# A change to a kernel

A Trainium2 kernel in raw Bass. Each change is traced through the code before it is run; then its result is given, and at the end why.

## The inputs

The reference program's inputs, by name, type and shape:

~~~text
L0_attn_x: float32 [2, 1024, 128]
L0_attn_W_kv_down: float32 [128, 128]
L0_attn_W_k_up: float32 [128, 128]
L0_attn_W_v_up: float32 [128, 128]
L0_attn_W_q: float32 [128, 128]
L0_attn_W_q_rope: float32 [128, 32]
L0_attn_W_k_rope: float32 [128, 32]
L0_attn_W_o: float32 [128, 128]
L0_ffn_gate_W: float32 [8, 128]
L0_ffn_w1_e: float32 [8, 128, 512]
L0_ffn_w3_e: float32 [8, 128, 512]
L0_ffn_w2_e: float32 [8, 512, 128]
L0_ffn_w1_s: float32 [8, 128, 64]
L0_ffn_w3_s: float32 [8, 128, 64]
L0_ffn_w2_s: float32 [8, 64, 128]
L1_attn_in_w: float32 [128, 512]
L1_attn_conv_w: float32 [256, 1, 4]
L1_attn_conv_b: float32 [256]
L1_attn_x_proj_w: float32 [256, 96]
L1_attn_dt_w: float32 [64, 256]
L1_attn_dt_b: float32 [256]
L1_attn_A_log: float32 [256, 16]
L1_attn_D: float32 [256]
L1_attn_out_w: float32 [256, 128]
L1_attn_norm_w: float32 [128]
L1_ffn_k0: bool [256, 512]
L1_ffn_k1: bool [512, 512]
L1_ffn_k2: bool [512, 128]
L1_ffn_s0: float32 []
L1_ffn_s1: float32 []
L1_ffn_s2: float32 []
~~~

## The kernel

This version passes the check below. Parts that the changes do not touch are left out, as marked.

~~~python
from contextlib import ExitStack, contextmanager
import concourse.bass as bass
from concourse import mybir
F32 = mybir.dt.float32
F32R = mybir.dt.float32r
BF16 = mybir.dt.bfloat16
U8 = mybir.dt.uint8
ALU = mybir.AluOpType
ACT = mybir.ActivationFunctionType
AX = mybir.AxisListType
P = 128
B, T, D = 2, 1024, 128
NT = T // P
NC = T // 512
# ... lines 15 to 18 left out
E, F, NS = 8, 512, 8
NF = F // P
DI, DS, DTR = 256, 16, 64
NHALF = DI // P
EPS = 1e-5
# ... lines 24 to 37 left out
def bits(ap):
    return ap.bitcast(F32)
@contextmanager
def stage(nc, of, *names):
    if of not in SEMAPHORES:
        SEMAPHORES[of] = {n: nc.alloc_semaphore(f"{of}_{n}") for n in names}
    sems = SEMAPHORES[of]
    with nc.Block() as block:
        yield block, sems
    for q in sems.values():
        nc.sync.sem_clear(q)
# ... lines 49 to 51 left out
def tile(s, bank, k):
    return s.ps[:, bank + k // 4, P * (k % 4):P * (k % 4 + 1)]
def tiles_of(s, bank, c):
    return s.ps[:, bank + c, :].rearrange("p (k d) -> p k d", d=D)
def half_of(x, c):
    return x[:, NT // NC * c:NT // NC * (c + 1), :]
def over_heads(rows, heads=GH):
    return rows[:, :].rearrange("p (o t) -> p o t", o=1).broadcast_to([ROPE_ROWS, heads, T])
def unit_width(c, kt):
    q0 = max(512 * c, P * kt)
    return q0, 512 * (c + 1) - q0
def allocate(nc, ctx):
    def sb(name, shape, dt=F32):
        return ctx.enter_context(nc.sbuf_tensor(name, shape, dt))
    s = Tensors()
    s.sb = sb
    s.ps = ctx.enter_context(nc.psum_tensor("banks", [P, 8, 512], F32))
    s.ident = sb("ident", [P, P])
    s.ident_b = sb("ident_b", [P, P], BF16)
    s.mask = sb("mask", [P, P])
    s.mask_b = sb("mask_b", [P, P], BF16)
    s.x = sb("x", [P, NT, D])
    s.xT = sb("xT", [P, T])
    s.stat = sb("stat", [P, NT, 6])
    s.mv = sb("mv", [P, NT, 2])
# ... lines 77 to 82 stand in the diff
    sb = s.sb
    s.head_rows = sb("head_rows", [P, NT, P])
    s.w = {}
    for n in ("W_q", "W_kv_down", "W_k_up", "W_v_up", "W_o"):
        s.w[n] = sb(n, [P, P])
    s.w_rot = sb("w_rot", [P, 2, 2, 3, DR])
    s.gate_dram = nc.dram_tensor("gate_rows", [E, T], F32, kind="Internal").ap()
    s.first_weights = nc.alloc_semaphore("first_weights")
    s.late_loaded = nc.alloc_semaphore("late_loaded")
    s.gate_wT = sb("gate_wT", [P, E])
    s.rank = sb("rank", [P, NT, E])
    s.in_w = sb("in_w", [P, 2 * DI])
    s.x_proj = sb("x_proj", [P, NHALF, P])
    s.dt_w = sb("dt_w", [DTR, DI])
    s.out_w = sb("out_w", [P, NHALF, D])
    s.conv_w = sb("conv_w", [P, NHALF, 4])
    s.a_neg = sb("a_neg", [P, NHALF, DS])
    s.cols = sb("cols", [P, 4, NHALF])
    s.bc_rows = sb("bc_rows", [P, 2 * DS], F32R)
    s.d0 = sb("dense0", [P, F], F32R)
    s.d1 = sb("dense1", [P, NF, F], F32R)
    s.d2 = sb("dense2", [P, NF, D], F32R)
    s.scales = sb("scales", [P, 3])
    with ExitStack() as ctx:
        def tmp(name, shape, dt=F32):
            return ctx.enter_context(nc.sbuf_tensor(name, shape, dt))
        w_rope = tmp("w_rope", [P, 2, DR])
        gate_w = tmp("gate_w", [E, D])
        bc_rows = tmp("bc_rows_f32", [P, 2 * DS])
        k0, k1, k2 = tmp("k0", [P, 2, F], U8), tmp("k1", [P, NF, F], U8), tmp("k2", [P, NF, D], U8)
        diff = tmp("diff", [P, F])
        def col(a):
            return a.rearrange("(h p o) -> p h o", p=P, o=1)
        xp = i["L1_attn_x_proj_w"].rearrange("(h p) n -> p h n", p=P)
        attention_loads = [
            (s.ident[:, :], i["ident"]), (s.mask[:, :], i["mask"]), (w_rope[:, 0, :], i["L0_attn_W_q_rope"]),
            (w_rope[:, 1, :], i["L0_attn_W_k_rope"])]
        gate_loads = [(gate_w[:, :], i["L0_ffn_gate_W"]), (bc_rows[:, :], i["bc_rows"]),
                      (s.a_neg[:, :, :], i["L1_attn_A_log"].rearrange("(h p) n -> p h n", p=P))]
        dense_loads = [(k, i[n].rearrange("(c p) f -> p c f", p=P))
                       for k, n in ((k0[:, :, :], "L1_ffn_k0"), (k1[:, :, :], "L1_ffn_k1"), (k2[:, :, :], "L1_ffn_k2"))]
        dense_loads += [(s.scales[:, n:n + 1], i[f"L1_ffn_s{n}"].partition_broadcast(P)) for n in range(3)]
        plain_loads = [(w[:, :], i[f"L0_attn_{n}"]) for n, w in s.w.items()]
        late_loads = [
            (s.head_rows[:, :, :], i["head_rows"]), (s.rank[:, :, :], i["rank"]), (s.in_w[:, :], i["L1_attn_in_w"]),
            (s.x_proj[:, :, 0:DTR + 2 * DS], xp), (s.x_proj[:, :, DTR + 2 * DS:P], xp[:, :, DTR:DTR + 2 * DS]),
            (s.dt_w[:, :], i["L1_attn_dt_w"]), (s.out_w[:, :, :], i["L1_attn_out_w"].rearrange("(h p) n -> p h n", p=P)),
            (s.conv_w[:, :, :], i["L1_attn_conv_w"].rearrange("(h p) o k -> p h (o k)", p=P)),
            (s.cols[:, 0, :].rearrange("p (h o) -> p h o", o=1), col(i["L1_attn_conv_b"])),
            (s.cols[:, 1, :].rearrange("p (h o) -> p h o", o=1), col(i["L1_attn_dt_b"])),
# ... lines 133 to 140 stand in the diff
                with nc.allow_non_contiguous_dma(reason="single columns"):
                    for loads, loaded in ((attention_loads, q["attention_loaded"]), (gate_loads, q["gate_loaded"]),
# ... lines 143 to 154 stand in the diff
                pe.wait_ge(q["gate_loaded"], 16 * len(gate_loads))
                nc.tensor.transpose(s.ps[:, 0, 0:E], gate_w[:, :], s.ident[0:E, 0:E]).then_inc(q["turned"], 1)
            @block.scalar
            def _(act):
                act.wait_ge(q["gate_loaded"], 16 * len(gate_loads))
                nc.scalar.activation(s.a_neg[:, :, :], s.a_neg[:, :, :], ACT.Exp).then_inc(q["exped"], 1)
# ... lines 161 to 166 stand in the diff
                h = DR // 2
                for n in range(3):
                    for w in range(2):
                        nc.vector.tensor_copy(s.w_rot[:, w, 0, n, :], w_rope[:, w, :])
                        nc.vector.tensor_scalar(s.w_rot[:, w, 1, n, 0:h], w_rope[:, w, h:DR], -1.0, None, ALU.mult)
                        nc.vector.tensor_copy(s.w_rot[:, w, 1, n, h:DR], w_rope[:, w, 0:h])
                dve.wait_ge(q["gate_loaded"], 16 * len(gate_loads))
                nc.vector.tensor_copy(s.bc_rows[:, :], bc_rows[:, :])
                dve.wait_ge(q["turned"], 1)
                nc.vector.tensor_copy(s.gate_wT[:, :], s.ps[:, 0, 0:E])
                dve.wait_ge(q["exped"], 1)
                nc.vector.tensor_scalar(s.a_neg[:, :, :], s.a_neg[:, :, :], -1.0, None, ALU.mult)
                dve.wait_ge(q["dense_loaded"], 16 * len(dense_loads))
                nc.vector.tensor_tensor(diff[:, :], k0[:, 0, :], k0[:, 1, :], ALU.subtract).then_inc(q["diffed"], 1)
                nc.vector.tensor_scalar(s.d1[:, :, :], k1[:, :, :], 2.0, -1.0, ALU.mult, ALU.add)
                nc.vector.tensor_scalar(s.d2[:, :, :], k2[:, :, :], 2.0, -1.0, ALU.mult, ALU.add)
# ... lines 183 to 193 stand in the diff
                    act.wait_ge(q["turned"], c + 1)
                    nc.scalar.copy(s.xT[:, 512 * c:512 * (c + 1)], s.ps[:, TURN_BANK + c, :])
        if source and source[0] == "scalar":
            @block.scalar
            def _(act):
                for c in range(NC):
                    source[1](act, q, c).then_inc(q["source_ready"], 1)
                copies(act)
        elif out is None and turn:
            @block.scalar
            def _(act):
                copies(act)
        @block.vector
        def _(dve):
            if source and source[0] == "vector":
                for c in range(NC):
                    source[1](dve, q, c).then_inc(q["source_ready"], 1)
            for c in range(NC):
                tiles = range(HT * c, HT * (c + 1))
                dve.wait_ge(q["product"], c + 1)
                terms(c).then_inc(q["summed"], 1)
                dve.wait_ge(q["summed"], c + 1)
                for k in tiles:
                    nc.vector.bn_stats(s.stat[:, k, :], s.x[:, k, :]).then_inc(q["stats"], 1)
                for k in tiles:
                    dve.wait_ge(q["stats"], k + 1)
                    nc.vector.bn_aggr(s.mv[:, k, :], s.stat[:, k, :]).then_inc(q["aggregated"], 1)
                dve.wait_ge(q["aggregated"], HT * (c + 1))
                nc.vector.tensor_scalar(s.veps[:, HT * c:HT * (c + 1)], s.mv[:, HT * c:HT * (c + 1), 1], EPS, None, ALU.add)\
                    .then_inc(q["with_eps"], 1)
            for k in range(NT):
                if k % HT == 0:
                    dve.wait_ge(q["rstd_ready"], k // HT + 1)
                nc.vector.tensor_scalar(s.x[:, k, :], s.x[:, k, :], s.mv[:, k, 0:1], s.rstd[:, k:k + 1],
                                        ALU.subtract, ALU.mult).then_inc(q["normed"], 1)
        @block.gpsimd
        def _(pool):
            for c in range(NC):
                half = slice(HT * c, HT * (c + 1))
                pool.wait_ge(q["with_eps"], c + 1)
# ... lines 234 to 239 stand in the diff
                if source:
                    pe.wait_ge(q["source_ready"], c + 1)
                for k in range(HT * c, HT * (c + 1)):
                    mm = product(k)
                mm.then_inc(q["product"], 1)
            if out is None and turn:
                for k in range(NT):
                    pe.wait_ge(q["normed"], k + 1)
                    mm = nc.tensor.transpose(s.ps[:, TURN_BANK + k // HT, P * (k % HT):P * (k % HT + 1)], s.x[:, k, :],
                                             s.ident[:, :])
                    if k % HT == HT - 1:
                        mm.then_inc(q["turned"], 1)
        if out is not None:
            @block.sync
            def _(sp):
                for c in range(NC):
                    sp.wait_ge(q["normed"], HT * (c + 1))
                    sp.dma_start(out[512 * c:512 * (c + 1), :].rearrange("(k p) d -> p k d", p=P),
                                 s.x[:, HT * c:HT * (c + 1), :]).then_inc(q["stored"], 16)
                sp.wait_ge(q["stored"], 16 * NC)
def projections(nc, s, t, x_row):
    ps = s.ps
    HT = NT // NC
    def cols(c):
# ... lines 264 to 268 left out
    with stage(nc, "projections", "x_loaded0", "x_loaded1", "rope_loaded", "turned", "xT_ready", "ckv_done", "q_done", "rot_done",
               "ckv_ready", "hi_ready", "lo_ready", "k_done", "v_done", "products", "rotated",
               "rot_hi", "rot_lo", "stacked", "filled", "stored", "stack_loaded") as (block, q):
        @block.sync
        def _(sp):
            for c in range(NC):
                sp.dma_start(s.x[:, HT * c:HT * (c + 1), :], x_row[cols(c), :].rearrange("(i p) d -> p i d", p=P))\
# ... lines 276 to 278 left out
            for w in range(2):
                sp.wait_ge(q["lo_ready"], NC * (w + 1))
                for part in range(2):
                    sp.dma_start(s.qk_dram[w, part], bits(t.nope[w][part][:, :])).then_inc(q["stored"], 16)
            sp.wait_ge(q["stored"], 64)
# ... lines 284 to 287 left out
        def _(pe):
# ... lines 289 to 292 left out
            for c in range(NC):
                pe.wait_ge(q["x_loaded0"] if c == 0 else q["x_loaded1"], 16)
                for k in range(HT * c, HT * (c + 1)):
                    mm = nc.tensor.transpose(tile(s, TURN, k), s.x[:, k, :], s.ident[:, :])
                mm.then_inc(q["turned"], 1)
# ... lines 298 to 313 left out
            for c in range(NC):
                for k in range(HT * c, HT * (c + 1)):
# ... lines 316 to 319 left out
        def _(act):
            def rotary_rows(w, c):
                act.wait_ge(q["rotated"], NC * w + c + 1)
                nc.scalar.copy(t.rot_st[w][:, cols(c)], t.rot[w][:, cols(c)]).then_inc(q["rot_hi"], 1)
            def low_rows(w, c):
                act.wait_ge(q["rot_lo"], NC * w + c + 1)
                lo = slice(2 * DR, 3 * DR) if w == 0 else slice(DR, 2 * DR)
                nc.scalar.copy(t.rot_st[w][lo, cols(c)], t.rot[w][lo, cols(c)]).then_inc(q["stacked"], 1)
            for c in range(NC):
                act.wait_ge(q["turned"], c + 1)
                nc.scalar.copy(s.xT[:, cols(c)], bank(TURN, c)).then_inc(q["xT_ready"], 1)
            for c in range(NC):
                act.wait_ge(q["ckv_done"], c + 1)
                nc.scalar.copy(t.ckvT[:, cols(c)], bank(LATENT, c)).then_inc(q["ckv_ready"], 1)
            for c in range(NC):
                act.wait_ge(q["q_done"], c + 1)
                nc.scalar.copy(t.nope[0][0][:, cols(c)], bank(Q, c)).then_inc(q["hi_ready"], 1)
            rotary_rows(0, 0)
            for c in range(NC):
                act.wait_ge(q["k_done"], c + 1)
                nc.scalar.copy(t.nope[1][0][:, cols(c)], bank(K, c)).then_inc(q["hi_ready"], 1)
# ... lines 341 to 347 left out
            for c in range(NC):
                act.wait_ge(q["v_done"], c + 1)
                nc.scalar.copy(t.v16[:, HT * c:HT * (c + 1), :, 0:HD],
                               bank(V, c).rearrange("p (i h d) -> p i h d", i=HT, d=HD))
            act.wait_ge(q["stacked"], 2 * NC)
            nc.scalar.copy(t.st[0][1][0:ROPE_ROWS, 0:K_HEADS_ACT, :], over_heads(t.rot_st[1], K_HEADS_ACT))
        @block.vector
        def _(dve):
            def low(w, c):
                dve.wait_ge(q["hi_ready"], NC * w + c + 1)
                nc.vector.tensor_tensor(t.nope[w][1][:, cols(c)], bank((Q, K)[w], c), bits(t.nope[w][0][:, cols(c)]),
                                        ALU.subtract).then_inc(q["lo_ready"], 1)
            def rotate(w, c):
# ... lines 361 to 363 left out
                nc.vector.tensor_tensor(t.rot[w][:, cols(c)], x, t.cos[:, cols(c)], ALU.mult).then_inc(q["products"], 1)
                if n >= NC:
                    dve.wait_ge(q["rotated"], n - 1)
                nc.vector.tensor_tensor(t.part[:, cols(c)], partner, t.sin[:, cols(c)], ALU.mult).then_inc(q["products"], 1)
                dve.wait_ge(q["products"], 2 * (n + 1))
                nc.vector.tensor_tensor(t.rot[w][:, cols(c)], t.rot[w][:, cols(c)], t.part[:, cols(c)], ALU.add)\
                    .then_inc(q["rotated"], 1)
            def rotary_low(w, c):
                dve.wait_ge(q["rot_hi"], NC * w + c + 1)
                nc.vector.tensor_tensor(t.rot[w][:, cols(c)], t.rot[w][:, cols(c)], bits(t.rot_st[w][:, cols(c)]),
# ... lines 374 to 392 left out
        def _(pool):
            for n in range(NST):
                passed(pool, q["filled"], n)
                nc.gpsimd.memset(bits(t.st[n][1][NOPE_ROW:P, :, :]), 1.0).then_inc(q["filled"], 1)
# ... lines 397 to 400 left out
def load_stack(sp, s, t, g, loaded):
    for w in range(2):
        for n in range(3):
            part = ((0, 0, 1), (0, 1, 0))[w][n]
            sp.dma_start(bits(t.st[g % NST][w][NOPE_ROW + HD * n:NOPE_ROW + HD * (n + 1), :, :]),
                         s.qk_dram[w, part, GH * HD * g:GH * HD * (g + 1), :].rearrange("(h d) t -> d h t", d=HD))\
                .then_inc(loaded, 16)
def attention(nc, s, t):
# ... lines 409 to 417 left out
    for ph in range(PHASES):
        for m in range(len(pieces[ph])):
            items.append(("piece", ph, m))
            if ph and m == TURN_LAG - 1:
                items.append(("turn", ph - 1, None))
    items.append(("turn", PHASES - 1, None))
    piece_number = {item: n for n, item in enumerate(x for x in items if x[0] == "piece")}
    first_piece = [piece_number["piece", ph, 0] for ph in range(PHASES)] + [len(piece_number)]
    bank_of, before, last_in = {}, {}, {}
# ... lines 427 to 429 left out
        before[item] = last_in.get(bank_of[item])
        last_in[bank_of[item]] = item
    def width(item):
        if item[0] == "turn":
# ... lines 434 to 437 left out
    bounds = [ahead] + [items.index(("turn", 2 * g + 1, None)) + 1 for g in range(NG)]
# ... lines 439 to 451 left out
    with stage(nc, "attention", "stack_loaded1", "stack_loaded2", "stack_loaded3", "filled", "rows_loaded",
               "v_copied", "max_ready", "max_used", "combined", "rounded", "split", "max_turned", "turn_copied",
               "scores_ready", "exp_done", "masked", "pv_done", "evacuated", "stored0", "stored1") as (block, q):
        stored = (q["stored0"], q["stored1"])
        @block.sync
        def _(sp):
            def rows(ph):
                g, c = ph // NC, ph % NC
                sp.wait_ge(q["turn_copied"], ph + 1)
                for r in range(2):
                    sp.dma_start(bits(t.st[g % NST][0][MAX_ROW + r:MAX_ROW + r + 1, :, 512 * c:512 * (c + 1)]),
                                 bits(t.nmT[GH * r:GH * (r + 1), :])).then_inc(q["rows_loaded"], 16)
            def store(g, c):
                sp.wait_ge(q["evacuated"], NC * g + c + 1)
                first = 4 * GH * (NC * g + c)
                sp.dma_start(t.den[first:first + 4 * GH, :],
                             t.pv[c][HD:P:32, :].rearrange("p (i t) -> p i t", t=P)).then_inc(stored[c], 16)
                for j in range(GH):
                    h = GH * g + j
                    sp.dma_start(t.uT[HD * h:HD * (h + 1), 512 * c:512 * (c + 1)],
                                 t.pv[c][32 * j:32 * j + HD, :]).then_inc(stored[c], 16)
# ... lines 473 to 475 left out
            for w in range(2):
                for j in range(GH):
                    sp.dma_start(bits(t.st[2][w][0:ROPE_ROWS, j, :]), bits(t.rot_st[w][:, :])).then_inc(q["stack_loaded2"], 16)
# ... lines 479 to 489 left out
            for c in range(NC):
                sp.wait_ge(stored[c], 16 * (GH + 1) * NG)
        @block.tensor
        def _(pe):
# ... lines 494 to 545 left out
            def values(n):
# ... lines 547 to 550 left out
                if kt >= 4 * c:
                    pe.wait_ge(q["masked"], NT * g + kt + 1)
# ... lines 553 to 570 left out
        def _(act):
            def evacuate(g, c):
                act.wait_ge(q["pv_done"], NU * g + (4 if c == 0 else NU))
                if g:
                    act.wait_ge(stored[c], 16 * (GH + 1) * g)
                nc.scalar.copy(t.pv[c][:, :], ps[:, PV_BANK, :]).then_inc(q["evacuated"], 1)
            def copy_turns(these):
                for item in these:
                    if item[0] == "turn":
# ... lines 580 to 583 left out
                        nc.scalar.copy(t.nmT[:, :], ps[0:2 * GH, bank_of[item], :]).then_inc(q["turn_copied"], 1)
            for w in range(2):
                nc.scalar.copy(t.st[1][w][0:ROPE_ROWS, :, :], over_heads(t.rot_st[w])).then_inc(q["filled"], 1)
# ... lines 587 to 618 left out
        def _(dve):
            for ph in range(PHASES):
# ... lines 621 to 637 left out
                nc.vector.tensor_copy(t.parts[:, 0, :, :], bits(t.hi[:, :, :])).then_inc(q["rounded"], 1)
                nc.vector.tensor_tensor(t.parts[:, 1, :, :], t.nm[:, c, :, :], bits(t.hi[:, :, :]), ALU.subtract)\
                    .then_inc(q["split"], 1)
def attention_output(nc, s, t, i):
    ps = s.ps
    with stage(nc, "attention_output", "inverted") as (block, q):
# ... lines 644 to 650 left out
        def _(pe):
            pe.wait_ge(s.late_loaded, s.late_loaded_count)
            pe.wait_ge(q["inverted"], 1)
            for k in range(NT):
                nc.tensor.matmul(ps[:, 2 + k // 4, P * (k % 4):P * (k % 4 + 1)], s.head_rows[:, k, :], t.rden[:, :],
                                 start=True, stop=True)
    def divide(dve, q, c):
        return nc.vector.tensor_tensor(t.oT[:, 512 * c:512 * (c + 1)], t.uT[:, 512 * c:512 * (c + 1)], ps[:, 2 + c, :], ALU.mult)
    layer_norm(nc, s, lambda k: nc.tensor.matmul(tile(s, 0, k), t.oT[:, P * k:P * (k + 1)], s.w["W_o"][:, :],
                                                 start=True, stop=True),
               lambda c: nc.vector.tensor_tensor(half_of(s.x, c), half_of(s.x, c), tiles_of(s, 0, c), ALU.add),
               source=("vector", divide))
def multi_head_attention(nc, s, t, x_row, rope):
    with ExitStack() as ctx:
        def sb(name, shape, dt=F32):
            return ctx.enter_context(nc.sbuf_tensor(name, shape, dt))
        t.rope_dram = rope
        t.st = [[sb(f"stack{n}{w}", [P, GH, T], F32R) for w in "qk"] for n in range(NST)]
        t.v16 = sb("v16", [P, NT, NH, 32])
# ... lines 670 to 679 left out
        with ExitStack() as early:
            def sbe(name, shape, dt=F32):
                return early.enter_context(nc.sbuf_tensor(name, shape, dt))
            t.vg = [sbe(f"vg{n}", [P, NT, GH, 32]) for n in range(2)]
# ... lines 684 to 701 left out
def load_weights(sp, t, i, k, loaded):
    for m, w in enumerate(step_weights(i, k)):
        dst = t.raw[k % 2][:, m, :]
        if m == 2:
            dst = dst.rearrange("p (c d) -> p c d", c=NF)
        elif k == 0:
            dst = dst.rearrange("p (n f) -> p n f", n=NS)
        sp.dma_start(dst, w).then_inc(loaded, 16)
def gating(nc, s, t, dve, q):
    def over_experts(ap):
        return ap.rearrange("p (i o) -> p i o", o=1).broadcast_to([P, NT, E])
    tt, red = nc.vector.tensor_tensor, nc.vector.tensor_reduce
    logits = s.ps[:, LOGIT_BANK, 0:E * NT].rearrange("p (i e) -> p i e", e=E)
# ... lines 715 to 721 left out
    tt(prob, logits, over_experts(t.m[:, :]), ALU.subtract).then_inc(q["gating_step"], 1)
    yield
    last()
    dve.wait_ge(q["exped"], 1)
    red(t.m[:, :], prob, AX.X, ALU.add).then_inc(q["gating_step"], 1)
# ... lines 727 to 731 left out
    tt(prob, prob, over_experts(t.m[:, :]), ALU.mult).then_inc(q["gating_step"], 1)
    yield
    last()
    tt(left, prob, prob, ALU.bypass).then_inc(q["gating_step"], 1)
    yield
    for k in range(2):
# ... lines 738 to 741 left out
        tt(pick, left, over_experts(t.m[:, :]), ALU.is_equal).then_inc(q["gating_step"], 1)
        yield
        last()
        tt(pick, pick, s.rank[:, :, :], ALU.mult).then_inc(q["gating_step"], 1)
# ... lines 746 to 750 left out
        tt(t.chosen[k][:, :, :], pick, over_experts(t.m[:, :]), ALU.is_equal).then_inc(q["gating_step"], 1)
        yield
        if k == 0:
            last()
            nc.vector.scalar_tensor_tensor(left, t.chosen[0][:, :, :], -2.0, left, ALU.mult, ALU.add)\
# ... lines 756 to 758 left out
    tt(pick, t.chosen[0][:, :, :], t.chosen[1][:, :, :], ALU.add).then_inc(q["gating_step"], 1)
    yield
    last()
    nc.vector.scalar_tensor_tensor(t.gates[:, :, :], pick, 0.5, prob, ALU.mult, ALU.mult).then_inc(q["gating_step"], 1)
    assert next(done, None) is None
def experts(nc, s, t, i):
# ... lines 765 to 769 left out
    with stage(nc, "experts", "weights_loaded0", "weights_loaded1", "gate_loaded0", "gate_loaded1", "whi_done",
               "wlo_done", "gated", "xghi_done", "xglo_done", "hidden_ready", "silu_done", "h_done", "hhi_done",
               "hlo_done", "acc_done", "first_hi", "first_lo", "xhi_done", "xlo_done", "logits", "gating_step", "exped", "turned", "rows",
               "gates_stored") as (block, q):
        weights_loaded = (q["weights_loaded0"], q["weights_loaded1"])
        gate_loaded = (q["gate_loaded0"], q["gate_loaded1"])
# ... lines 776 to 784 left out
        def is_step(k, step):
            return isinstance(k, int) and k == step
# ... lines 787 to 789 left out
        def _(sp):
            for k in range(1, NE):
# ... lines 792 to 801 left out
                sp.dma_start(t.gate[p][:, :], s.gate_dram[k - 1].partition_broadcast(P)).then_inc(gate_loaded[p], 16)
        @block.tensor
        def _(pe):
# ... lines 805 to 837 left out
            def turn_gates():
                pe.wait_ge(q["gating_step"], GATING_STEPS)
                for n in range(NT):
                    mm = nc.tensor.transpose(ps[0:E, LOGIT_BANK + n // 4, P * (n % 4):P * (n % 4 + 1)], t.gates[:, n, :],
                                             s.ident[:, :])
                mm.then_inc(q["turned"], 1)
# ... lines 844 to 852 left out
            for n in range(NT):
# ... lines 854 to 860 left out
        def _(act):
            def prepare(k, p, before):
                for m in range(3):
# ... lines 864 to 869 left out
                    nc.scalar.copy(t.w[p][0][:, m, :], t.raw[p][:, m, :]).then_inc(q["whi_done"], 1)
                    yield
                for c in range(NC):
                    act.wait_ge(q["gated"], (k - 1) * NC + c + 1)
                    nc.scalar.copy(t.xghi[p][:, chunk(c)], t.xg[:, chunk(c)]).then_inc(q["xghi_done"], 1)
# ... lines 875 to 880 left out
            def high(k, u):
# ... lines 882 to 884 left out
                nc.scalar.copy(t.h[0][u % 4][:, :], t.hf[u % 2][:, :]).then_inc(q["hhi_done"], 1)
            def units(k, p, pieces):
                for u in range(NUNIT):
# ... lines 888 to 890 left out
                    if is_step(k, 0) and u == TURN_UNIT + 1:
                        act.wait_ge(q["turned"], 1)
                        nc.scalar.copy(t.gateT[:, :], ps[0:E, LOGIT_BANK:LOGIT_BANK + 2, :]).then_inc(q["rows"], 1)
# ... lines 894 to 899 left out
            nc.scalar.copy(t.xhi[:, :], s.xT[:, :]).then_inc(q["xhi_done"], 1)
            for m in range(3):
                nc.scalar.copy(t.w[0][0][:, m, :], t.raw[0][:, m, :]).then_inc(q["first_hi"], 1)
            act.wait_ge(q["gating_step"], 2)
            nc.scalar.activation(t.prob[:, :, :], t.prob[:, :, :], ACT.Exp).then_inc(q["exped"], 1)
            schedule(act, prepare, units)
        @block.gpsimd
        def _(pool):
            def units(k, p, pieces):
                for u in range(NUNIT):
                    n = k * NUNIT + u
                    pool.wait_ge(q["hhi_done"], n + 1)
                    nc.gpsimd.tensor_tensor(t.h[1][u % 4][:, :], t.hf[u % 2][:, :], bits(t.h[0][u % 4][:, :]), ALU.subtract)\
# ... lines 913 to 915 left out
        def _(dve):
            def gate_input(k, p, before):
                for c in range(NC):
                    if c == 0:
                        dve.wait_ge(gate_loaded[p], before * 16 + 16)
                    if not is_step(k, 1):
                        dve.wait_ge(q["xglo_done"], (k - 1) * NC + c - 1)
                    nc.vector.tensor_tensor(t.xg[:, chunk(c)], s.xT[:, chunk(c)], t.gate[p][:, chunk(c)], ALU.mult)\
                        .then_inc(q["gated"], 1)
                    yield
            def prepare(k, p, before):
                if not is_step(k, 1):
                    yield from gate_input(k, p, before)
                for m in range(3):
                    dve.wait_ge(q["whi_done"], (k - 1) * 3 + m + 1)
                    nc.vector.tensor_tensor(t.w[p][1][:, m, :], t.raw[p][:, m, :], bits(t.w[p][0][:, m, :]), ALU.subtract)\
# ... lines 932 to 937 left out
                for c in range(NC):
                    dve.wait_ge(q["xghi_done"], (k - 1) * NC + c + 1)
                    nc.vector.tensor_tensor(t.xglo[p][:, chunk(c)], t.xg[:, chunk(c)], bits(t.xghi[p][:, chunk(c)]), ALU.subtract)\
# ... lines 941 to 943 left out
            def units(k, p, pieces):
                for u in range(NUNIT):
                    n = k * NUNIT + u
                    dve.wait_ge(q["silu_done"], n + 1)
                    passed(dve, q["hlo_done"], n - 1)
                    if is_step(k, 0):
                        nc.vector.scalar_tensor_tensor(t.hf[u % 2][:, :], t.g[u % 2][:, :], 0.5 / NS, ps[:, U + u % 2, :],
                                                       ALU.mult, ALU.mult).then_inc(q["h_done"], 1)
                        for _ in range(6):
                            next(gate_steps, None)
                    else:
                        nc.vector.tensor_tensor(t.hf[u % 2][:, :], t.g[u % 2][:, :], ps[:, U + u % 2, :], ALU.mult)\
                            .then_inc(q["h_done"], 1)
                    if u >= (3 if is_step(k, 0) else 2):
                        next(pieces, None)
                for _ in pieces:
                    pass
            dve.wait_ge(q["xhi_done"], 1)
            nc.vector.tensor_tensor(t.xlo[:, :], s.xT[:, :], bits(t.xhi[:, :]), ALU.subtract).then_inc(q["xlo_done"], 1)
            for m in range(3):
                if m == 2:
                    next(gate_steps)
                dve.wait_ge(q["first_hi"], m + 1)
                nc.vector.tensor_tensor(t.w[0][1][:, m, :], t.raw[0][:, m, :], bits(t.w[0][0][:, m, :]), ALU.subtract)\
                    .then_inc(q["first_lo"], 1)
            schedule(dve, prepare, units)
# ... lines 970 to 978 stand in the diff
    t.gates = sb("gates", [P, NT, E])
    t.m = sb("gate_max", [P, NT])
    t.gateT = sb("gateT", [E, T])
    t.raw = [sb(f"raw{n}", [P, 3, F]) for n in range(2)]
    t.w = [[sb(f"w{n}{h}", [P, 3, F], F32R) for h in ("hi", "lo")] for n in range(2)]
    t.gate = [sb(f"gate{n}", [P, T]) for n in range(2)]
    t.xg = sb("xg", [P, T])
    t.xhi, t.xlo = sb("xhi", [P, T], F32R), sb("xlo", [P, T], F32R)
    t.xghi = [sb(f"xghi{n}", [P, T], F32R) for n in range(2)]
    t.xglo = [sb(f"xglo{n}", [P, T], F32R) for n in range(2)]
    t.g = [sb(f"silu{n}", [P, 512]) for n in range(2)]
    t.hf = [sb(f"h{n}", [P, 512]) for n in range(2)]
    t.h = [[sb(f"h{h}{n}", [P, 512], F32R) for n in range(4)] for h in ("hi", "lo")]
    t.accT = sb("accT", [P, T])
def first_layer(nc, s, i, x_row):
    with ExitStack() as ctx:
        def sb(name, shape, dt=F32):
            return ctx.enter_context(nc.sbuf_tensor(name, shape, dt))
        t = Tensors()
        t.den = sb("den", [P, P])
        t.uT = s.xT
        multi_head_attention(nc, s, t, x_row, i["rope"])
        t.rden = sb("rden", [P, P])
        t.oT = sb("oT", [P, T])
        allocate_experts(sb, t)
        attention_output(nc, s, t, i)
        experts(nc, s, t, i)
        nc.sync.sem_clear(s.first_weights)
        expert_output(nc, s, t)
def mixer_inputs(nc, s, t):
    ps = s.ps
    TURN_BANK, U_BANK, X_BANK, DT_BANK = 0, 2, 2, 4
    def cols(c):
        return slice(512 * c, 512 * (c + 1))
    def u_bank(c, h):
        return ps[:, U_BANK + 2 * h + c, :]
    def res_bank(c, h):
        return ps[:, (6, 0)[h] + c, :]
    def dt_bank(c, h):
# ... lines 1018 to 1041 stand in the diff
                    for h in range(NHALF):
                        dve.wait_ge(q["conv_start"], NHALF * c + h + 1)
                        if k:
                            dve.wait_ge(q["conv"], 6 * c + 2 * k + h - 1)
                        nc.vector.scalar_tensor_tensor(t.conv[h][:, cols(c)], t.upad[h][:, 512 * c + k:512 * (c + 1) + k],
                                                       s.conv_w[:, h, k:k + 1], t.conv[h][:, cols(c)],
                                                       ALU.mult, ALU.add).then_inc(q["conv"], 1)
            for c in range(NC):
                dve.wait_ge(q["x_dbl"], c + 1)
                nc.vector.tensor_copy(t.dt[:, cols(c)], ps[0:DTR, X_BANK + c, :]).then_inc(q["dt_ready"], 1)
                nc.vector.tensor_copy(t.bc[DTR:P, cols(c)], ps[DTR:P, X_BANK + c, :]).then_inc(q["bc_hi"], 1)
                dve.wait_ge(q["bc_hi"], c + 1)
                tt(t.bc[DTR + 2 * DS:P, cols(c)], ps[DTR + 2 * DS:P, X_BANK + c, :], bits(t.bc[DTR + 2 * DS:P, cols(c)]),
                   ALU.subtract)
            for n, (c, h) in enumerate(HALVES):
                dve.wait_ge(q["parts"], 2 * (n + 1))
                tt(t.delta[h][:, cols(c)], t.dpos[h][:, cols(c)], t.dlog[h][:, cols(c)], ALU.add)\
                    .then_inc(q["delta_ready"], 1)
                dve.wait_ge(q["delta_ready"], n + 1)
                tt(t.du[h][:, cols(c)], t.delta[h][:, cols(c)], t.u[h][:, cols(c)], ALU.mult)
        @block.gpsimd
        def _(pool):
# ... lines 1064 to 1072 stand in the diff
                pe.wait_ge(q["normed"], c + 1)
                for k in range(HT * c, HT * (c + 1)):
                    mm = nc.tensor.transpose(tile(s, TURN_BANK, k), t.h[:, k, :], s.ident[:, :])
                mm.then_inc(q["turned"], 1)
            for c, h in HALVES:
                pe.wait_ge(q["hT_ready"], c + 1)
                nc.tensor.matmul(u_bank(c, h), s.in_w[:, P * h:P * (h + 1)], t.hT[:, cols(c)], start=True, stop=True)\
                    .then_inc(q["u_done"], 1)
            for c, h in HALVES:
                nc.tensor.matmul(res_bank(c, h), s.in_w[:, DI + P * h:DI + P * (h + 1)], t.hT[:, cols(c)], start=True,
                                 stop=True).then_inc(q["res_done"], 1)
            for c in range(NC):
                pe.wait_ge(q["u_ready"], NHALF * (c + 1))
                for h in range(NHALF):
                    mm = nc.tensor.matmul(ps[:, X_BANK + c, :], s.x_proj[:, h, :], t.u[h][:, cols(c)], start=h == 0,
                                          stop=h == NHALF - 1)
                mm.then_inc(q["x_dbl"], 1)
            for n, (c, h) in enumerate(HALVES):
                pe.wait_ge(q["dt_ready"], c + 1)
                pe.wait_ge(q["res_read"], n + 1)
                nc.tensor.matmul(dt_bank(c, h), s.dt_w[:, P * h:P * (h + 1)], t.dt[:, cols(c)], start=True, stop=True)\
                    .then_inc(q["delta_in"], 1)
        @block.scalar
        def _(act):
            def silus(c):
# ... lines 1098 to 1100 left out
                for h in range(NHALF):
                    act.wait_ge(q["conv"], 6 * c + 5 + h)
                    nc.scalar.activation(t.u[h][:, cols(c)], t.conv[h][:, cols(c)], ACT.Silu).then_inc(q["u_ready"], 1)
            for c in range(NC):
                act.wait_ge(q["turned"], c + 1)
                nc.scalar.activation(t.hT[:, cols(c)], ps[:, TURN_BANK + c, :], ACT.Copy, scale=s.cols[:, 3, 0:1])\
                    .then_inc(q["hT_ready"], 1)
            for n, (c, h) in enumerate(HALVES):
                act.wait_ge(q["u_done"], n + 1)
                nc.scalar.activation(t.conv[h][:, cols(c)], u_bank(c, h), ACT.Identity, scale=s.conv_w[:, h, 3:4],
                                     bias=s.cols[:, 0, h:h + 1])
                nc.scalar.copy(t.upad[h][:, 3 + 512 * c:3 + 512 * (c + 1)], u_bank(c, h)).then_inc(q["conv_start"], 1)
# ... lines 1113 to 1124 left out
def scan(nc, s, t):
# ... lines 1126 to 1129 left out
    with stage(nc, "scan", "b_ready", "c_ready", "c_copied", "decay", "input", "state", "weighted", "last_weighted",
               "summed") as (block, q):
        @block.tensor
        def _(pe):
            def spread(bank, n):
                for c in range(NC):
                    mm = nc.tensor.matmul(ps[:, bank + c, :], s.bc_rows[:, n:n + 1].broadcast_to([P, P]),
                                          t.bc[:, 512 * c:512 * (c + 1)], start=True, stop=True)
# ... lines 1138 to 1160 left out
        def _(act):
            for n in range(DS):
# ... lines 1163 to 1170 left out
                nc.scalar.copy(t.c[n % 2][:, :], flat(CC)).then_inc(q["c_copied"], 1)
        @block.vector
        def _(dve):
            for n in range(DS):
                for h in range(NHALF):
# ... lines 1176 to 1178 left out
                    nc.vector.tensor_tensor(t.inp[h][:, :], t.du[h][:, :], flat(BB), ALU.mult).then_inc(q["input"], 1)
                for h in range(NHALF):
# ... lines 1181 to 1185 left out
                    nc.vector.tensor_tensor_scan(t.state[h][n % 2][:, :], t.decay[h][n % 2][:, :], t.inp[h][:, :], 0.0,
                                                 ALU.mult, ALU.add).then_inc(q["state"], 1)
# ... lines 1188 to 1190 left out
            nc.vector.tensor_tensor(t.w[1][(DS - 1) % 2][:, :], t.state[1][(DS - 1) % 2][:, :], t.c[(DS - 1) % 2][:, :],
                                    ALU.mult).then_inc(q["last_weighted"], 1)
        @block.gpsimd
        def _(pool):
            for n in range(DS):
                for h in range(NHALF):
# ... lines 1197 to 1203 left out
                    nc.gpsimd.tensor_tensor(t.w[h][n % 2][:, :], t.state[h][n % 2][:, :], t.c[n % 2][:, :], ALU.mult)\
                        .then_inc(q["weighted"], 1)
def mixer_output(nc, s, t):
    def gate(dve, q, c):
        half = slice(512 * c, 512 * (c + 1))
        for h in range(NHALF):
            nc.vector.scalar_tensor_tensor(t.du[h][:, half], t.u[h][:, half], s.cols[:, 2, h:h + 1], s.ps[:, 2 * h + c, :],
                                           ALU.mult, ALU.add).then_inc(q["summed_y"], 1)
        for h in range(NHALF):
            dve.wait_ge(q["summed_y"], NHALF * c + h + 1)
            last = nc.vector.tensor_tensor(t.delta[h][:, half], t.du[h][:, half], t.sres[h][:, half], ALU.mult)
        return last
    def product(k):
        for h in range(NHALF):
            mm = nc.tensor.matmul(tile(s, 4, k), t.delta[h][:, P * k:P * (k + 1)], s.out_w[:, h, :],
                                  start=h == 0, stop=h == NHALF - 1)
        return mm
    layer_norm(nc, s, product,
               lambda c: nc.vector.scalar_tensor_tensor(half_of(s.x, c), half_of(s.x, c), 2.0, tiles_of(s, 4, c),
                                                        ALU.mult, ALU.add),
               source=("vector", gate))
def second_layer_mixer(nc, s):
    with ExitStack() as ctx:
        def sb(name, shape, dt=F32):
            return ctx.enter_context(nc.sbuf_tensor(name, shape, dt))
        t = Tensors()
        t.conv, t.u, t.sres, t.dpos, t.dlog, t.delta, t.du, t.inp = (
            [sb(f"{n}{h}", [P, T]) for h in range(NHALF)]
            for n in ("conv", "u", "sres", "dpos", "dlog", "delta", "du", "inp"))
        t.decay, t.state, t.w = (
# ... lines 1234 to 1240 stand in the diff
        t.c = [sb(f"c{k}", [P, T]) for k in range(2)]
        mixer_inputs(nc, s, t)
        scan(nc, s, t)
        mixer_output(nc, s, t)
def second_layer_dense(nc, s, out_row):
    ps = s.ps
    with ExitStack() as ctx:
        def sb(name, shape, dt=F32):
            return ctx.enter_context(nc.sbuf_tensor(name, shape, dt))
        xp = [sb(f"dx{h}", [P, T], F32R) for h in range(2)]
        hf = [sb(f"dh{n}", [P, T]) for n in range(2)]
        hp = [[sb(f"dh{layer}{h}", [P, NF, T], F32R) for h in range(2)] for layer in range(2)]
        with stage(nc, "second_layer_dense", "x_hi", "x_lo", "product", "relu_done", "hi_done", "lo_done",
                   "out") as (block, q):
            @block.tensor
            def _(pe):
                for n in range(2 * NF):
                    layer, f = n // NF, n % NF
                    bank = 2 * (n % 4)
                    if n == 0:
                        pe.wait_ge(q["x_lo"], 1)
                    if n >= 4:
                        pe.wait_ge(q["relu_done"], n - 3)
                    for c in range(NC):
# ... lines 1265 to 1272 left out
                    mm.then_inc(q["product"], 1)
# ... lines 1274 to 1281 left out
            def _(act):
                for n in range(2 * NF):
                    act.wait_ge(q["product"], n + 1)
# ... lines 1285 to 1289 left out
            def _(dve):
                nc.vector.tensor_copy(xp[0][:, :], s.xT[:, :]).then_inc(q["x_hi"], 1)
                dve.wait_ge(q["x_hi"], 1)
                nc.vector.tensor_tensor(xp[1][:, :], s.xT[:, :], bits(xp[0][:, :]), ALU.subtract).then_inc(q["x_lo"], 1)
                for n in range(2 * NF):
# ... lines 1295 to 1298 left out
                    nc.vector.tensor_tensor(lo, hf[n % 2][:, :], bits(hi), ALU.subtract).then_inc(q["lo_done"], 1)
        yT = hf[0]
        def copy(act, q, c):
            return nc.scalar.copy(yT[:, 512 * c:512 * (c + 1)], ps[:, c, :])
        layer_norm(nc, s, lambda k: nc.tensor.transpose(tile(s, 2, k), yT[:, P * k:P * (k + 1)], s.ident[:, :]),
                   lambda c: nc.vector.scalar_tensor_tensor(half_of(s.x, c), tiles_of(s, 2, c), s.scales[:, 2:3],
                                                            half_of(s.x, c), ALU.mult, ALU.add), source=("scalar", copy), out=out_row)
STAGES = 9
def post_ln_network(nc, i, out):
    SEMAPHORES.clear()
    with ExitStack() as ctx:
        s = allocate(nc, ctx)
        setup(nc, s, i)
# ... lines 1312 to 1319 left out
def dump(nc, s, o):
    with stage(nc, "dump", "d") as (block, q):
# ... lines 1322 to 1330 left out
def constants():
# ... lines 1332 to 1335 left out
    heads = np.zeros((NG, NC, GH, NT // NC, NT, NH, HD), np.float32)
    for h in range(NH):
        for k in range(NT):
            heads[h // GH, k // (NT // NC), h % GH, k % (NT // NC), k, h] = 1.0
    heads = heads.reshape(P, NT, P)
    rank = np.tile((E - np.arange(E)).astype(np.float32), (P, NT, 1))
    bc = np.zeros((P, 2 * DS), np.float32)
    for n in range(2 * DS):
        bc[DTR + n, n] = bc[DTR + 2 * DS + n, n] = 1.0
    return {"bc_rows": bc, "rank": rank, "ident": np.eye(P, dtype=np.float32), "mask": np.triu(np.full((P, P), -1e30, np.float32), 1),
            "rope": rope, "head_rows": heads}
def kernel(**inputs):
# ... lines 1348 to 1359 left out
    out = nc.dram_tensor("out_0", (B, T, D), F32, kind="ExternalOutput").ap()
# ... lines 1361 to 1363 left out
~~~

## The check

Each version is built for the chip and then run in the instruction-level simulator with its race detector on. The run must end, and the outputs must be finite and agree with the reference within bounds. A version can fail by a data race, a semaphore race, a deadlock, NaN or inf, wrong values, a read of memory that it has not written, or a refusal by the build. The simulator fills memory that was never written with NaN and refuses most reads of bytes that still belong to an earlier tile. The race detector takes semaphore waits and drains, with what follows from them, as order. Queue order serves between TensorE's matmuls and transposes, except in the row-tile case below; on another engine it does not order a compute instruction's write after an earlier compute instruction's read, whatever the distance. It also counts as data races, when nothing orders them, two engines on one PSUM bank and 32-partition quadrant, reads included; two matmuls from different row tiles of one tiling mode into one bank and quadrant; and two Pool instructions in which different Q7 cores both read or both write the same 16 partitions, the cores being counted from each operand's start partition. A wait on an engine's compute instruction covers its earlier compute instructions. Most reads of SBUF or PSUM bytes last written under another tensor's name are refused, padding included.

## Change 1, to the kernel above

~~~diff
--- before.py
+++ after.py
@@ -77,6 +77,8 @@
     s.veps = sb("veps", [P, NT])
     s.rstd = sb("rstd", [P, NT])
     s.neghalf = sb("neghalf", [P, NT])
+    s.eps = sb("eps", [P, NT])
+    s.rms = sb("rms", [P, NT])
     s.qk_dram = nc.dram_tensor("qk_scratch", [2, 2, P, T], F32, kind="Internal").ap()
     return s
 def setup(nc, s, i):
@@ -133,8 +135,9 @@
             (s.cols[:, 2, :].rearrange("p (h o) -> p h o", o=1), col(i["L1_attn_D"])),
             (s.cols[:, 3, 0:1], i["L1_attn_norm_w"].rearrange("(p o) -> p o", o=1)),
         ]
-        s.late_loaded_count = 16 * len(late_loads)
-        with stage(nc, "setup", "attention_loaded", "gate_loaded", "dense_loaded", "plain_loaded", "turned", "exped",
+        ON_POOL = 7
+        s.late_loaded_count = 16 * (len(late_loads) - ON_POOL)
+        with stage(nc, "setup", "attention_loaded", "gate_loaded", "dense_loaded", "plain_loaded", "late_loaded", "turned", "exped",
                    "diffed") as (block, q):
             @block.sync
             def _(sp):
@@ -143,12 +146,15 @@
                                           (dense_loads, q["dense_loaded"]), (plain_loads, q["plain_loaded"])):
                         for dst, src in loads:
                             sp.dma_start(dst, src).then_inc(loaded, 16)
+                    for dst, src in late_loads[ON_POOL:]:
+                        sp.dma_start(dst, src).then_inc(s.late_loaded, 16)
                 sp.wait_ge(q["plain_loaded"], 16 * len(plain_loads))
             @block.gpsimd
             def _(pool):
                 with nc.allow_non_contiguous_dma(reason="single columns"):
-                    for dst, src in late_loads:
-                        pool.dma_start(dst, src).then_inc(s.late_loaded, 16)
+                    for dst, src in late_loads[:ON_POOL]:
+                        pool.dma_start(dst, src).then_inc(q["late_loaded"], 16)
+                pool.wait_ge(q["late_loaded"], 16 * ON_POOL)
             @block.tensor
             def _(pe):
                 pe.wait_ge(q["attention_loaded"], 16 * len(attention_loads))
@@ -161,6 +167,7 @@
             @block.vector
             def _(dve):
                 nc.vector.memset(s.neghalf[:, :], -0.5)
+                nc.vector.memset(s.eps[:, :], EPS)
                 dve.wait_ge(q["attention_loaded"], 16 * len(attention_loads))
                 nc.vector.tensor_copy(s.ident_b[:, :], s.ident[:, :])
                 nc.vector.tensor_copy(s.mask_b[:, :], s.mask[:, :])
@@ -183,11 +190,12 @@
                 nc.vector.tensor_scalar(s.scales[:, 0:2], s.scales[:, 0:2], 2.0, None, ALU.mult)
                 dve.wait_ge(q["diffed"], 1)
                 nc.vector.tensor_scalar(s.d0[:, :], diff[:, :], 2.0, None, ALU.mult)
-def layer_norm(nc, s, product, terms, source=None, out=None, turn=True):
+def layer_norm(nc, s, product, terms, source=None, out=None, turn=True, behind_rstd=None):
     HT = NT // NC
     TURN_BANK = 6
     with stage(nc, "layer_norm", "source_ready", "product", "summed", "stats", "aggregated", "with_eps", "rstd_ready",
-               "normed", "turned", "stored", "summed_y") as (block, q):
+               "normed", "turned", "stored", "summed_y",
+               "rms_step") as (block, q):
         def copies(act):
             if out is None and turn:
                 for c in range(NC):
@@ -234,6 +242,8 @@
                 passed(pool, q["rstd_ready"], c)
                 nc.gpsimd.tensor_tensor(s.rstd[:, half], s.veps[:, half], s.neghalf[:, half], ALU.pow)\
                     .then_inc(q["rstd_ready"], 1)
+            if behind_rstd:
+                behind_rstd(pool, q)
         @block.tensor
         def _(pe):
             for c in range(NC):
@@ -970,9 +980,19 @@
 def expert_output(nc, s, t):
     def copy(act, q, c):
         return nc.scalar.copy(t.accT[:, 512 * c:512 * (c + 1)], s.ps[:, 4 + c, :])
+    def rms(pool, q):
+        tt = nc.gpsimd.tensor_tensor
+        pool.wait_ge(q["rstd_ready"], NC)
+        tt(s.rms[:, :], s.rstd[:, :], s.rstd[:, :], ALU.mult).then_inc(q["rms_step"], 1)
+        pool.wait_ge(q["rms_step"], 1)
+        tt(s.rms[:, :], s.rms[:, :], s.mv[:, :, 1], ALU.mult).then_inc(q["rms_step"], 1)
+        pool.wait_ge(q["rms_step"], 2)
+        tt(s.rms[:, :], s.rms[:, :], s.eps[:, :], ALU.add).then_inc(q["rms_step"], 1)
+        pool.wait_ge(q["rms_step"], 3)
+        tt(s.rms[:, :], s.rms[:, :], s.neghalf[:, :], ALU.pow)
     layer_norm(nc, s, lambda k: nc.tensor.transpose(tile(s, 0, k), t.accT[:, P * k:P * (k + 1)], s.ident[:, :]),
                lambda c: nc.vector.tensor_tensor(half_of(s.x, c), half_of(s.x, c), tiles_of(s, 0, c), ALU.add),
-               source=("scalar", copy), turn=False)
+               source=("scalar", copy), turn=False, behind_rstd=rms)
 def allocate_experts(sb, t):
     t.prob, t.pick, t.left = (sb(n, [P, NT, E]) for n in ("prob", "pick", "left"))
     t.chosen = [sb(f"chosen{k}", [P, NT, E]) for k in range(2)]
@@ -1018,24 +1038,18 @@
         return ps[:, DT_BANK + 2 * h + c, :]
     HALVES = [(c, h) for c in range(NC) for h in range(NHALF)]
     HT = NT // NC
-    with stage(nc, "mixer_inputs", "step", "rms", "normed", "turned", "hT_ready", "u_done", "conv_start", "conv", "padded",
+    with stage(nc, "mixer_inputs", "normed", "turned", "hT_ready", "u_done", "conv_start", "conv", "padded",
                "u_ready", "res_done", "res_read", "x_dbl", "dt_ready", "bc_hi", "delta_in", "log_step", "parts",
                "delta_ready") as (block, q):
         @block.vector
         def _(dve):
             tt = nc.vector.tensor_tensor
-            tt(t.ss[:, :], s.rstd[:, :], s.rstd[:, :], ALU.mult).then_inc(q["step"], 1)
-            dve.wait_ge(q["step"], 1)
-            tt(t.ss[:, :], t.ss[:, :], s.mv[:, :, 1], ALU.mult).then_inc(q["step"], 1)
-            dve.wait_ge(q["step"], 2)
-            nc.vector.tensor_scalar(t.ss[:, :], t.ss[:, :], EPS, None, ALU.add).then_inc(q["step"], 1)
-            nc.vector.memset(bits(t.bc[0:DTR, :]), 0.0)
-            dve.wait_ge(q["rms"], 1)
             for c in range(NC):
                 half = slice(HT * c, HT * (c + 1))
                 tt(t.h[:, half, :], s.x[:, half, :],
-                   t.ss[:, half].rearrange("p (i o) -> p i o", o=1).broadcast_to([P, HT, D]), ALU.mult)\
+                   s.rms[:, half].rearrange("p (i o) -> p i o", o=1).broadcast_to([P, HT, D]), ALU.mult)\
                     .then_inc(q["normed"], 1)
+            nc.vector.memset(bits(t.bc[0:DTR, :]), 0.0)
             dve.wait_ge(q["padded"], 2)
             for c in range(NC):
                 for k in range(3):
@@ -1064,9 +1078,6 @@
             for h in range(NHALF):
                 passed(pool, q["padded"], h)
                 nc.gpsimd.memset(t.upad[h][:, 0:3], 0.0).then_inc(q["padded"], 1)
-            pool.wait_ge(q["padded"], 2)
-            pool.wait_ge(q["step"], 3)
-            nc.gpsimd.tensor_tensor(t.ss[:, :], t.ss[:, :], s.neghalf[:, :], ALU.pow).then_inc(q["rms"], 1)
         @block.tensor
         def _(pe):
             for c in range(NC):
@@ -1234,7 +1245,6 @@
             [[sb(f"{n}_{h}{k}", [P, T]) for k in range(2)] for h in range(NHALF)] for n in ("decay", "state", "w"))
         t.h = sb("h_norm", [P, NT, D])
         t.hT = sb("hT", [P, T])
-        t.ss = sb("ss", [P, NT])
         t.upad = [sb(f"upad{h}", [P, T + 3]) for h in range(NHALF)]
         t.bc = sb("bc", [P, T], F32R)
         t.dt = sb("dt", [DTR, T])
~~~

### Trace

1. Hunks in order.
   - `allocate`: new SBUF tensors `s.eps` and `s.rms`, each [128, 8] fp32.
   - `setup` counts: `ON_POOL = 7`; `s.late_loaded_count` becomes 16 × (12 − 7); a stage semaphore `late_loaded` is added.
   - `setup` sync: SP issues `late_loads[7:]` on `s.late_loaded`.
   - `setup` gpsimd: Pool issues `late_loads[:7]` on `q["late_loaded"]` and waits for them.
   - `setup` vector: `memset(s.eps, EPS)`.
   - `layer_norm`: parameter `behind_rstd`, semaphore `rms_step`, and a call at the end of the Pool program.
   - `expert_output`: four Pool instructions write `s.rms`.
   - `mixer_inputs`: the DVE chain on `t.ss`, the Pool pow, and semaphores `step` and `rms` go; the memset of `t.bc[0:DTR]` moves behind the normalising multiplies.
   - `second_layer_mixer`: `t.ss` goes.

2. The load split. The list holds head_rows, rank, in_w, two x_proj pieces, dt_w and out_w (7), then conv_w and four `cols` loads (5). SP therefore adds 5 × 16 = 80 to `s.late_loaded`, and the count is 16 × 5 = 80. Pool adds 7 × 16 = 112 to `q["late_loaded"]` and waits for `16 * ON_POOL` = 112. Both waits ask for the full sum of one semaphore, so no partial sum meets them. The Trainium skill's DMA page says only the full increment of 16 per DMA means all data landed; these totals respect that.

3. Can the stage's clear hit `q["late_loaded"]` while increments are still coming? Pool's last setup instruction waits for 112, and `sem_clear` follows the end of the Block. All seven DMAs have landed by then. `s.late_loaded` is not in the stage's dictionary, so SP's five DMAs may still run past the Block without being cleared. The names are `setup_late_loaded` and `late_loaded`, so they do not coincide.

4. Who needs the five loads that may outlive setup? `conv_w` and `cols` are read in `mixer_inputs` and `mixer_output`. Before those, `attention_output` has `pe.wait_ge(s.late_loaded, s.late_loaded_count)`, in a Block that ends earlier. The destinations are persistent tensors, not `tmp` ones, so nothing reuses their bytes while they fly. The seven Pool loads, `head_rows` and `rank` among them, are complete by the end of setup, earlier than their readers. In the second batch row `s.late_loaded` still holds 80, if no unseen line clears it; no printed line does.

5. Is moving five loads to SP legal? They are plain fp32 copies with no cast and no accumulate, which HWDGE takes. They stand inside `allow_non_contiguous_dma`, since the `for` has the indent of the loop before it. The largest is `conv_w`, 128 × 8 elements, far below any descriptor limit. SP's later `wait_ge(q["plain_loaded"], ...)` still covers the plain loads.

6. `s.eps`: DVE writes all 8 columns in setup, with no increment. The reader is Pool in `expert_output`, many Blocks later. The end of a Block must order engines for the kernel's own hand-offs: for example, `t.bc` gets its last write in `mixer_inputs` without an increment and is used by another stage. The finiteness of `s.eps` is settled by this full-width memset, under its own name.

7. The new Pool chain, run by hand. With NC = 2, Pool waits `with_eps` ≥ 1, writes `rstd[:, 0:4]` (`rstd_ready` 1), waits `with_eps` ≥ 2, and writes `rstd[:, 4:8]` (`rstd_ready` 2). Then `rms` waits `rstd_ready` ≥ 2. The first multiply reads both halves of `rstd`, writes `s.rms`, `rms_step` = 1. Pool waits 1; the multiply by `s.mv[:, :, 1]` gives 2. It waits 2; adding `s.eps` gives 3. It waits 3; the pow runs last. Every write of `s.rms` thus follows a wait on the previous access, so neither read-after-write nor write-after-read on Pool is open. The GPSIMD page of the Trainium skill warns that consecutive Pool instructions are no barrier between Q7 cores; here every operand starts at partition 0 and each link has a wait besides.

8. Does Pool read `s.mv` while DVE writes it? `bn_aggr` for half c increments `aggregated`; DVE waits `aggregated` ≥ 4(c+1) before the `veps` instruction that increments `with_eps`. Pool has waited `with_eps` ≥ 2, so all eight aggregates are in. Afterwards DVE only reads `s.mv` and `s.rstd` in the normalising loop, and Pool reads too. No writer overlaps. No operand is in PSUM, and the stride-2 view [128, 8] is one ordinary pattern.

9. The last pow has no increment. Can DVE in `mixer_inputs` read `s.rms` early? The reader is in the next stage's Block, after the end of `layer_norm`'s Block and its clears. The normalised `s.x` crosses the same boundary: with `turn=False` and `out=None` nobody waits for `normed` there, and the same stage reads it. So the question reduces to whether the Block boundary drains Pool as well as DVE. The clears from SP after the Block need every engine's waits finished, Pool's included; the Block's definition is not printed. With a drain there the access is ordered.

10. Semaphore reuse: `rms_step` is created with the other `layer_norm` names on the first call, is untouched in calls with `behind_rstd=None`, goes to 3 in `expert_output`, and is cleared after the Block. The next batch row begins at 0. The third increment is waited on, so no clear is pending against an increment. Two semaphores come and two go, so the number allocated is unchanged.

11. Values. The old chain computed rstd² · var + EPS, then the power −0.5. The new one computes the same terms in the same order, with EPS as a tensor instead of an immediate. `s.mv` and `s.rstd` are those of `expert_output`, the same state the old DVE code found. `s.rms[:, half]` broadcast to [128, 4, 128] matches `t.h[:, half, :]`.

12. Removed waits in `mixer_inputs`. `rms` gated DVE on Pool's pow, which has moved to the earlier Block. Pool's wait `padded` ≥ 2 served only that pow; DVE's own `dve.wait_ge(q["padded"], 2)` remains before `upad` is read. No remaining line names `step` or `rms`, so no wait is left without a source.

13. The moved memset: DVE clears rows 0 to 63 of `t.bc`. Later DVE copies write rows 64 to 127, and the partial subtract stays within those. The readers are `scan`'s matmuls in the next Block. PE's start now depends only on `normed` ≥ 1 and 2, which DVE produces without Pool. No cycle arises.

14. Space grows by 64 bytes per partition outside the mixer and by 32 bytes in it; the attention total cannot be formed because its allocations are partly omitted.

15. Forecast: all counts agree, and the Pool chain is closed link by link. The riskiest new access is DVE's read of `s.rms` after an unsignalled pow; the end of the `with nc.Block()` in `stage` closes it. Remaining doubt lies in unseen users of `s.late_loaded`. A pass is expected.

Verdict before the run: it passes the check (chance of passing: 88 in 100).

### Result

The version passed the check.

## Why change 1 passed

A near version failed with a semaphore race:

~~~text
SemaphoreRace: SP (I-70) increments semaphore 101:late_loaded from 112 to 128 and is not ordered after Pool (I-145)'s wait for it >= 112, which can be met by Pool (I-78) (incremented it to 16), Pool (I-79) (incremented it to 32), Pool (I-80) (incremented it to 48), Pool (I-81) (incremented it to 64), Pool (I-82) (incremented it to 80), Pool (I-83) (incremented it to 96), Pool (I-84) (incremented it to 112) and also by Pool (I-79) (incremented it to 32), Pool (I-80) (incremented it to 48), Pool (I-81) (incremented it to 64), Pool (I-82) (incremented it to 80), Pool (I-83) (incremented it to 96), Pool (I-84) (incremented it to 112) and this update: on hardware the wait may pass after either.
~~~

From that version to this one:

~~~diff
--- before.py
+++ after.py
@@ -136,7 +136,7 @@
             (s.cols[:, 3, 0:1], i["L1_attn_norm_w"].rearrange("(p o) -> p o", o=1)),
         ]
-        s.late_loaded_count = 16 * len(late_loads)
         ON_POOL = 7
-        with stage(nc, "setup", "attention_loaded", "gate_loaded", "dense_loaded", "plain_loaded", "turned", "exped",
+        s.late_loaded_count = 16 * (len(late_loads) - ON_POOL)
+        with stage(nc, "setup", "attention_loaded", "gate_loaded", "dense_loaded", "plain_loaded", "late_loaded", "turned", "exped",
                    "diffed") as (block, q):
             @block.sync
@@ -154,5 +154,6 @@
                 with nc.allow_non_contiguous_dma(reason="single columns"):
                     for dst, src in late_loads[:ON_POOL]:
-                        pool.dma_start(dst, src).then_inc(s.late_loaded, 16)
+                        pool.dma_start(dst, src).then_inc(q["late_loaded"], 16)
+                pool.wait_ge(q["late_loaded"], 16 * ON_POOL)
             @block.tensor
             def _(pe):
~~~

The easiest place to break was the split of `late_loads` over two issuing engines. Pool issues 7 loads (112), SP issues 5 (80).

In the near version Pool still wrote `.then_inc(s.late_loaded, 16)`, so both engines raised one semaphore to 192, the count PE waited for. The message names a Pool wait (I-145) for 112 on that semaphore. The hunk shows Pool's setup lines up to `@block.tensor` without such a wait; it is likely a builder-made wait at the end of Pool's Block. SP's I-70 could raise the count from 112 to 128 unordered with it, so SP's landings could stand in for a Pool load that had not landed.

The passing version gives Pool `q["late_loaded"]`, raised by Pool alone to 112 and met by `pool.wait_ge(q["late_loaded"], 16 * ON_POOL)`. SP alone raises `s.late_loaded` to 80, the new `s.late_loaded_count`.

The rule, that an increment which a wait did not count must be ordered after the wait or after the increments that it counted, fits the message. The DMA skill page supports it for the chip: DMAs in flight on a shared semaphore can fill each other's count. The original kernel had one issuer on `s.late_loaded`. The `s.rms` chain held too, each link having its `rms_step` wait.

The trace in hindsight. Step 2 decided it: 112 and 80 fall on separate semaphores, each awaited at its full sum; step 3 adds that the clear comes after Pool's wait. Neither step asked what a shared semaphore would do, though the DMA page was cited.

Step 7 is false in "Every write of `s.rms` thus follows a wait on the previous access": the first write follows only `rstd_ready` ≥ 2, an `s.rstd` count. For a second row, the previous access of `s.rms` is the DVE multiply in `mixer_inputs`, separated by Blocks rather than by that wait.

Steps 6 and 9 rest on the unprinted Block boundary. The pass settles, for the simulator, step 9's hand-off and the doubt about unseen users of `s.late_loaded`.

To carry over. When a list of DMAs is split over Pool and SP, as here, check that each semaphore has one issuer; otherwise a wait for one engine's share can be met by the other's.
